# A change to a kernel

A Trainium2 kernel in raw Bass. Each change is traced through the code before it is run; then its result is given, and at the end why.

## The inputs

From the reference program:

~~~python
kernel_name = 'mk_prb_d1_jaxref_r4_77c3dc'
_drawn_inputs = setup_inputs
def setup_inputs(seed: int=0):
    np.random.seed(seed)
    _w = jnp.asarray
    def _L0_attn_setup():
        import jax, jax.numpy as jnp
        import numpy as np
        B, S, DIN, DIM = (1, 1024, 256, 256)
        NH, NKV = (16, 4)
        HD = DIM // NH
        GS = NH // NKV
        key = jax.random.key(seed)
        ks = jax.random.split(key, 5)
        def w(k, shape, fan_in):
            return jax.random.normal(k, shape, jnp.float32) * fan_in ** (-0.5)
        return {'x': jax.random.normal(ks[0], (B, S, DIN), jnp.float32), 'wq': w(ks[1], (DIM, DIN), DIN), 'wk': w(ks[2], (NKV * HD, DIN), DIN), 'wv': w(ks[3], (NKV * HD, DIN), DIN), 'wo': w(ks[4], (DIM, DIM), DIM)}
    _L0_attn_in = _L0_attn_setup()
    def _L0_ffn_setup():
        import jax, jax.numpy as jnp
        import numpy as np
        B, N, D = (4, 1024, 256)
        E, S, F = (16, 64, 512)
        DO = 256
        EPS = 1e-05
        def _layernorm(x, g, b):
            mu = jnp.mean(x, axis=-1, keepdims=True)
            var = jnp.mean(jnp.square(x - mu), axis=-1, keepdims=True)
            return (x - mu) * jax.lax.rsqrt(var + EPS) * g + b
        key = jax.random.key(seed)
        ks = jax.random.split(key, 8)
        d = {'x': jax.random.normal(ks[0], (B, N, D), dtype=jnp.float32), 'norm_g': jnp.ones((D,), jnp.float32), 'norm_b': jnp.zeros((D,), jnp.float32), 'slot_g': jnp.ones((D,), jnp.float32), 'slot_b': jnp.zeros((D,), jnp.float32), 'scale': jnp.ones((1,), jnp.float32), 'slot_embeds': jax.random.normal(ks[1], (E, S, D), jnp.float32) / np.sqrt(D), 'Wg': jax.random.normal(ks[2], (E, D, F), jnp.float32) * np.sqrt(2.0 / (D + F)), 'bg': jnp.zeros((E, F), jnp.float32), 'Wu': jax.random.normal(ks[3], (E, D, F), jnp.float32) * np.sqrt(2.0 / (D + F)), 'bu': jnp.zeros((E, F), jnp.float32), 'Wd': jax.random.normal(ks[4], (E, F, DO), jnp.float32) * np.sqrt(2.0 / (F + DO)), 'bd': jnp.zeros((E, DO), jnp.float32)}
        return d
    _L0_ffn_in = _L0_ffn_setup()
    _d = {'L0_attn_x': _L0_attn_in['x'], 'L0_attn_wq': _L0_attn_in['wq'], 'L0_attn_wk': _L0_attn_in['wk'], 'L0_attn_wv': _L0_attn_in['wv'], 'L0_attn_wo': _L0_attn_in['wo'], 'L0_ffn_norm_g': _L0_ffn_in['norm_g'], 'L0_ffn_norm_b': _L0_ffn_in['norm_b'], 'L0_ffn_slot_g': _L0_ffn_in['slot_g'], 'L0_ffn_slot_b': _L0_ffn_in['slot_b'], 'L0_ffn_scale': _L0_ffn_in['scale'], 'L0_ffn_slot_embeds': _L0_ffn_in['slot_embeds'], 'L0_ffn_Wg': _L0_ffn_in['Wg'], 'L0_ffn_bg': _L0_ffn_in['bg'], 'L0_ffn_Wu': _L0_ffn_in['Wu'], 'L0_ffn_bu': _L0_ffn_in['bu'], 'L0_ffn_Wd': _L0_ffn_in['Wd'], 'L0_ffn_bd': _L0_ffn_in['bd']}
    _x0 = _d['L0_attn_x']
    _d['L0_attn_x'] = jax.random.normal(jax.random.fold_in(jax.random.key(seed), 1), (4, 2048, 256), dtype=_x0.dtype)
    del _x0
    return _d
def setup_inputs(seed=0):
    import zlib
    import numpy as np
    out = dict(_drawn_inputs(seed))
    spreads = {'L0_ffn_norm_g': (1.0, 0.2),
     'L0_ffn_norm_b': (0.0, 0.1),
     'L0_ffn_slot_g': (1.0, 0.2),
     'L0_ffn_slot_b': (0.0, 0.1),
     'L0_ffn_bg': (0.0, 0.1),
     'L0_ffn_bu': (0.0, 0.1),
     'L0_ffn_bd': (0.0, 0.1)}
    factors = {}
    for name, (base, spread) in spreads.items():
        noise = np.random.default_rng([zlib.crc32(name.encode()), seed]).standard_normal(out[name].shape)
        drawn = base * np.exp(spread * noise) if base else spread * noise
        out[name] = jnp.asarray(drawn.astype(out[name].dtype))
    for name, factor in factors.items():
        out[name] = (out[name] * factor).astype(out[name].dtype)
    return out
~~~

## The kernel

This version passes the check below. Parts that the changes do not touch are left out, as marked.

~~~python
from contextlib import ExitStack
import concourse.bass as bass
from concourse import mybir
ALU = mybir.AluOpType
ACT = mybir.ActivationFunctionType
AX = mybir.AxisListType
F32 = mybir.dt.float32
BF16 = mybir.dt.bfloat16
F32R = mybir.dt.float32r
RMAX = bass.bass_isa.ReduceOp.max
P = 128
B, S, D = 4, 2048, 256
NH, NKV, HD = 16, 4, 16
GS = NH // NKV
# ... lines 15 to 20 left out
CH = 512
TPC = CH // P
CPB = S // CH
NCH = TOK // CH
# ... lines 25 to 29 left out
RG = 64
NRG = P // RG
HL = GS // NRG
VW = 32
# ... lines 34 to 42 left out
def wait_apart(eng, sem, value, passed):
    eng.wait_ge(sem, value)
    eng.sem_inc(passed, 1)
def prepare(nc, w, io):
    with ExitStack() as ctx:
# ... lines 48 to 55 left out
        bank = a.ps("bank", [P, 8, 512])
# ... lines 57 to 62 left out
        jobs.append(([(wq[:, m, k * P:(k + 1) * P], P, (k * DK + m) * P) for k in range(DK) for m in range(DK)],
                     w["wqT"][:, :, :].rearrange("p k n -> p (k n)"), P))
        jobs.append(([(wkv[:, k * P:(k + 1) * P], P, k * P) for k in range(DK)],
                     w["wkvT"][:, :, :].rearrange("p k n -> p (k n)"), P))
        jobs.append(([(wo[:, m, k * P:(k + 1) * P], P, (k * DK + m) * P) for k in range(DK) for m in range(DK)],
                     w["woT"][:, :, :].rearrange("p k n -> p (k n)"), P))
        jobs.append(([(bgr[:, f * P:(f + 1) * P], E, f * E) for f in range(F // P)],
                     w["bgT"][:, :, :].rearrange("p f e -> p (f e)"), P))
        jobs.append(([(bur[:, f * P:(f + 1) * P], E, f * E) for f in range(F // P)],
                     w["buT"][:, :, :].rearrange("p f e -> p (f e)"), P))
        jobs.append(([(gb[:, :], 2 * DK, 0)], w["gbT"][:, :], P))
        for k in range(DK):
            for h in range(SB // 4):
                jobs.append(([(se[:, 4 * h + j, k * P:(k + 1) * P], P, j * P) for j in range(4)],
                             w["seTh"][:, k, h * 512:(h + 1) * 512], P))
        with nc.Block() as block:
            @block.sync
            def _(sp):
# ... lines 81 to 92 left out
                for i, v in enumerate(("norm_g", "norm_b")):
# ... lines 94 to 97 left out
            def _(pool):
# ... lines 99 to 106 left out
                tri = w["causal"][:, CH - P:CH]
# ... lines 108 to 114 left out
            def _(dve):
# ... lines 116 to 140 left out
                for i, (parts, dest, _) in enumerate(jobs):
                    dve.wait_ge(turned, i + 1)
                    src = bank[:, i % 8, 0:dest.shape[1]]
                    if i == 0:
                        for k in range(DK):
                            for r in range(NRG):
                                ins = nc.vector.tensor_copy(
                                    w["wqT"][:, k, :].rearrange("p (g d r e) -> p r g e d", g=NKV, d=HD, r=NRG)[:, r],
                                    bank[:, 0, k * D:(k + 1) * D].rearrange("p (g e r d) -> p r g e d", g=NKV, r=NRG,
# ... lines 150 to 160 left out
            def _(pe):
                pe.wait_ge(made, 2)
                pe.wait_ge(loaded, 16 * (NLOAD + 1))
                for i, (parts, dest, _) in enumerate(jobs):
# ... lines 165 to 168 left out
                    for src, rows, col in parts:
                        last = nc.tensor.transpose(bank[:, i % 8, col:col + rows], src, ident[0:rows, 0:rows])
                    last.then_inc(turned, 1)
def project(nc, w, io, scr):
    with ExitStack() as ctx:
        a = Alloc(nc, ctx, "proj")
        passed = a.sem("passed")
# ... lines 176 to 179 left out
        xT = a.sb("xT", [P, 2, DK, CH])
        yT = a.sb("yT", [P, 2, DK, CH])
        part = a.sb("part", [P, 2, 3, 2, CH], F32R)
        vT = a.sb("vT", [64, CH])
        v = a.sb("v", [P, 2, NKV, TPC, VW])
        xTp = a.ps("xTp", [P, DK, CH])
        yTp = a.ps("yTp", [P, DK, CH])
        pj = a.ps("pj", [P, 3, CH])
# ... lines 188 to 203 left out
        rows = lambda s: slice(64, 128) if s == 2 else slice(0, 128)
# ... lines 205 to 213 left out
        with nc.Block() as block:
            @block.sync
            def _(sp):
# ... lines 217 to 220 left out
                def chunk(i, j, q):
                    sp.wait_ge(y_ready, i * TPC + TPC)
                    sp.dma_start(scr["y"][i], y[:, q]).then_inc(out[q], 16)
                    wait_apart(sp, low_ready, 3 * i + 6, passed)
                    for m in range(2):
                        sp.dma_start(scr["q_out"][i, m], part[:, q, m].bitcast(F32)).then_inc(out[q], 16)
                    sp.dma_start(scr["k_out"][i], part[64:128, q, 2].bitcast(F32)).then_inc(out[q], 16)
# ... lines 228 to 237 left out
            def _(dve):
# ... lines 239 to 241 left out
                def stats(r, i, j, q):
# ... lines 243 to 251 left out
                    wait_apart(dve, st_done[r], i * 2 * TPC + TPC, passed)
                    for t in range(TPC):
                        nc.vector.bn_aggr(mv[:, r, q, t, :], st[:, r, t, :]).then_inc(st_done[r], 1)
                def norm(r, i, j, q):
                    src, dst, ready = ((x, xn, xn_ready), (xn, y, y_ready))[r]
# ... lines 257 to 263 left out
                    for t in range(TPC):
                        nc.vector.tensor_scalar(dst[:, q, t], src[:, q, t], mv[:, r, q, t, 0:1],
                                                rs[:, r, q, t:t + 1], ALU.subtract, ALU.mult).then_inc(ready, 1)
                def splits(i, q):
                    for s in range(3):
                        dve.wait_ge(high_ready, 3 * i + s + 1)
                        r = rows(s)
                        nc.vector.tensor_tensor(part[r, q, s, 1, :], pj[r, s, :], part[r, q, s, 0, :].bitcast(F32),
# ... lines 272 to 288 left out
            def _(pool):
                def roots(r, i, q):
                    wait_apart(pool, st_done[r], i * 2 * TPC + 2 * TPC, passed)
# ... lines 292 to 305 left out
            def _(act):
# ... lines 307 to 320 left out
                def step(i, j, q):
# ... lines 322 to 324 left out
                    for s in range(3):
                        r = rows(s)
                        act.wait_ge(pj_ready, 3 * i + s + 1)
                        if s == 2:
                            act.wait_ge(vp_ready, i + 1)
                            nc.scalar.copy(vT[:, :], pj[0:64, 2, :]).then_inc(vT_ready, 1)
                        nc.scalar.copy(part[r, q, s, 0, :], pj[r, s, :]).then_inc(high_ready, 1)
                    if not known(i) or i + 1 <= LAST:
                        x_turned(i + 1, j + q, 1 - q)
                    for k in range(DK):
                        act.wait_ge(yT_ready, DK * (i + 2) + k + 1)
                        nc.scalar.activation(yT[:, q, k, :], yTp[:, k, :], ACT.Identity,
                                             scale=w["gbT"][:, k:k + 1],
                                             bias=w["gbT"][:, DK + k:DK + k + 1]).then_inc(yT_kept, 1)
                x_turned(0, 0, 0)
                steps(step, act)
                values(LAST, LAST % 2)
            @block.tensor
            def _(pe):
                def turn_x(i, q):
                    pe.wait_ge(xn_ready, i * TPC + 3 * TPC)
                    for k in range(DK):
                        pe.wait_ge(xT_kept, DK * i + k + 1)
                        for t in range(TPC):
                            last = nc.tensor.transpose(xTp[:, k, t * P:(t + 1) * P], xn[:, q, t, k * P:(k + 1) * P],
                                                       idn[:])
                        last.then_inc(xT_ready, 1)
                def turn_y(i, q):
                    pe.wait_ge(y_ready, i * TPC + TPC)
                    for k in range(DK):
                        pe.wait_ge(yT_kept, DK * i + k + 1)
                        for t in range(TPC):
                            last = nc.tensor.transpose(yTp[:, k, t * P:(t + 1) * P], y[:, q, t, k * P:(k + 1) * P],
                                                       idn[:])
                        last.then_inc(yT_ready, 1)
                def products(i, q):
                    pe.wait_ge(xT_kept, DK * i + 2 * DK)
                    for s in range(3):
                        pe.wait_ge(low_ready, 3 * i + s + 1)
                        for k in range(DK):
                            lhsT = w["wqT"][:, k, s * P:(s + 1) * P] if s < 2 else w["wkvT"][:, k, :]
                            last = nc.tensor.matmul(pj[:, s, :], lhsT, xT[:, q, k, :], start=(k == 0),
                                                    stop=(k == DK - 1))
                        last.then_inc(pj_ready, 1)
                def turn_v(i):
                    pe.wait_ge(v_ready, i + 1)
                    wait_apart(pe, vT_ready, i + 1, passed)
                    for t in range(TPC):
                        last = nc.tensor.transpose(vp[:, t, 0:64], vT[:, t * P:(t + 1) * P], idn[0:64, 0:64])
                    last.then_inc(vp_ready, 1)
                def step(i, j, q):
                    if not known(i) or i >= 1:
                        turn_v(i - 1)
                    products(i, q)
                    if not known(i) or i + 1 <= LAST:
                        turn_x(i + 1, 1 - q)
                    turn_y(i, q)
                turn_x(0, 0)
                steps(step, pe)
                turn_v(LAST)
def attend(nc, w, scr):
    def chunk_units(c):
        full = [(c, kb) for kb in range(TPC * c)]
        diag = [(c, TPC * c + i) for i in range(TPC)]
        if c == 0:
            return [diag[i] for i in (0, 3, 1, 2)]
        n = len(full) + TPC
        at = [(2 * i + 1) * n // (2 * TPC) for i in range(TPC)]
        rest = iter(full)
        return [diag[at.index(k)] if k in at else next(rest) for k in range(n)]
    UNITS = [u for c in range(CPB) for u in chunk_units(c)]
    NU = len(UNITS)
    NBG = B * NKV
    STEPS = NBG * NU
# ... lines 399 to 407 stand in the diff
        return [next(diag) if k in at else next(full) for k in range(n)]
    MAXES = [x for c in range(CPB) for pair in zip(chunk_maxes(c, 1), chunk_maxes(c, 0)) for x in pair]
    NM = len(MAXES)
# ... lines 411 to 417 stand in the diff
    NPR = 4
    FIRST_LOADS = {0: 1, 16: 2, 56: 3}
    first = [u for u in range(NU) if u == 0 or UNITS[u - 1][0] != UNITS[u][0]]
    final = [u for u in range(NU) if u == NU - 1 or UNITS[u + 1][0] != UNITS[u][0]]
    on_diag = [u for u, (c, kb) in enumerate(UNITS) if kb >= TPC * c]
    last_max = [max(n for n, x in enumerate(MAXES) if x[0] == c) + 1 for c in range(CPB)]
    ALL_STEPS = range(-LEAD, STEPS + C_LAG + 1)
    def unit(n):
        c, kb = UNITS[n % NU]
        return n // NU, c, kb, max(0, kb - TPC * c) * P
    def maxes_of(s):
        lo = MPS * (s + LEAD)
        return [k for k in range(lo, lo + MPS) if k < NBG * NM]
    def m_events(s):
        lo, hi = MPS * (s + LEAD), MPS * (s + LEAD + 1)
        return [(bg, c) for bg in range(NBG) for c in range(CPB) if lo < bg * NM + last_max[c] <= hi]
    def c_events(s, lag):
        n = s - lag
        return [(n // NU, UNITS[n % NU][0])] if 0 <= n < STEPS and n % NU in final else []
    def program(s):
        xs = [("x", k) for k in maxes_of(s)]
        ev = [("m",) + e for e in m_events(s - M_LAG)] + [("c",) + e for e in c_events(s, C_LAG)]
        if not 0 <= s < STEPS:
            st = [None] * GS
        else:
            st = [("s", s, h) for h in range(GS)]
        av = [("a", s - AV_LAG)] if 0 <= s - AV_LAG < STEPS else []
# ... lines 445 to 453 stand in the diff
        passed = a.sem("passed")
        qs = a.sb("qs", [P, NKV, CPB, HL * CH], F32R)
        ks = a.sb("ks", [P, NKV, S], F32R)
        v = a.sb("v", [P, NKV, TPB, VW])
        pr = a.sb("pr", [P, NPR, GS, CH])
        junk = a.sb("junk", [P, 2, CH], BF16)
        mx = a.sb("mx", [P, 2, ROWS, CPB])
        nm = a.sb("nm", [P, ROWS])
        nml = a.sb("nml", [P, NRG, 2, HL * TPC], F32R)
        mrow = a.sb("mrow", [2 * ROWS, CPB, P], F32R)
        cT = a.sb("cT", [P, 2, CH])
        rz = a.sb("rz", [P, TPC, GS])
        cn = a.sb("cn", [P, CPB, TPC, GS * HD])
        ring = a.ps("ring", [P, NBANK, CH])
        acc = a.ps("acc", [P, CH])
        sem = a.sem
        loaded = [sem(f"loaded{g}") for g in range(NKV)]
        zeroed = [sem(f"zeroed{g}") for g in range(NKV)]
        m_rows = [sem(f"m_rows{c}") for c in range(CPB)]
        c_out = [sem(f"c_out{c}") for c in range(CPB)]
        ones_set = [sem(f"ones_set{g}") for g in range(NKV)]
        nm_max = sem("nm_max")
        (sT_ready, exp_done, mask_done, pv_done, mb_ready, mb_used, m_step, nm_ready,
         cT_ready, rz_ready) = (
            sem(n) for n in ("sT_ready", "exp_done", "mask_done", "pv_done", "mb_ready",
# ... lines 479 to 491 stand in the diff
                def load(b, g):
                    for j in range(len(Q_PART)):
                        for rg in range(NRG):
                            r = slice(RG * rg + HD * j, RG * rg + HD * (j + 1))
                            if b == 0 and HD * j >= 32:
                                sp.wait_ge(zeroed[g], 2 * NRG)
                            sp.dma_start(qs[r, g].bitcast(F32), scr["q_in"][b, Q_PART[j], g, rg]).then_inc(loaded[g], 16)
                            sp.dma_start(ks[r, g].bitcast(F32), scr["k_in"][b, K_PART[j], g]).then_inc(loaded[g], 16)
                    sp.dma_start(v[:, g].rearrange("p (c t) w -> p c (t w)", c=CPB),
                                 scr["v_in"][b, :, g]).then_inc(loaded[g], 16)
                def load_first(g):
                    load(0, g)
                    for rg in range(NRG):
                        for hl in range(2):
                            row = RG * rg + KR + hl
                            sp.dma_start(ks[row:row + 1, g, :].bitcast(F32),
                                         w["ones"][0:S // 64, :].bitcast(F32)).then_inc(ones_set[g], 16)
                load_first(0)
                for s in ALL_STEPS:
                    if s in FIRST_LOADS:
                        load_first(FIRST_LOADS[s])
                    for e in program(s):
                        if e[0] == "m":
                            _, bg, c = e
                            sp.wait_ge(mb_used, turn[e] + 1)
                            for rg in range(NRG):
                                row = RG * rg + KR
                                sp.dma_start(qs[row:row + 2, bg % NKV, c, :].bitcast(F32),
                                             mrow[rg * ROWS:(rg + 1) * ROWS, c, :].bitcast(F32)).then_inc(m_rows[c], 16)
                        elif e[0] == "c":
                            _, bg, c = e
                            g = bg % NKV
                            sp.wait_ge(mb_used, turn[e] + 1)
                            sp.dma_start(scr["ctx_out"][bg // NKV, c, :, :, g * GS * HD:(g + 1) * GS * HD],
                                         cn[:, c]).then_inc(c_out[c], 16)
                    bg = (s - AV_LAG) // NU
                    if s >= NU and (s - AV_LAG) % NU == 0 and bg + NKV - 1 < NBG:
                        sp.wait_ge(pv_done, bg * NU)
                        load((bg - 1) // NKV + 1, (bg - 1) % NKV)
                for c in range(CPB):
                    sp.wait_ge(c_out[c], 16 * NBG)
            @block.gpsimd
            def _(pool):
                for g in range(1, NKV):
                    for rg in range(NRG):
                        r = slice(RG * rg + 32, RG * (rg + 1))
                        nc.gpsimd.memset(qs[r, g].bitcast(F32), 0.0).then_inc(zeroed[g], 1)
                        nc.gpsimd.memset(ks[r, g].bitcast(F32), 0.0).then_inc(zeroed[g], 1)
                for g in range(1, NKV):
                    pool.wait_ge(zeroed[g], 2 * NRG)
                for s in ALL_STEPS:
                    if 0 <= s < STEPS and s % NU in on_diag:
                        bg, c, kb, off = unit(s)
                        wait_apart(pool, exp_done, GS * s + GS, passed)
                        blk = pr[:, s % NPR, :, off:off + P]
                        nc.gpsimd.affine_select(out=blk, in_=blk, compare_op=ALU.is_ge, fill=0.0, base=0,
                                                pattern=[[0, GS], [1, P]],
                                                channel_multiplier=-1).then_inc(mask_done, 1)
                    for bg, c in m_events(s):
                        m = bg * CPB + c
                        if m >= 1:
                            pool.wait_ge(mb_ready, turn["m", (m - 1) // CPB, (m - 1) % CPB] + 1)
                        pool.wait_ge(nm_max, m + 1)
                        by_group = nm[:].rearrange("p (r x) -> p r x", r=NRG)
                        nc.gpsimd.tensor_copy(nml[:, :, 0, :], by_group).then_inc(m_step, 1)
                        pool.wait_ge(m_step, m + 1)
                        nc.gpsimd.tensor_tensor(nml[:, :, 1, :], by_group, nml[:, :, 0, :].bitcast(F32),
                                                ALU.subtract).then_inc(nm_ready, 1)
            @block.scalar
            def _(act):
                for s in ALL_STEPS:
                    if 0 <= s < STEPS:
                        bg, c, kb, off = unit(s)
                        if s >= NPR:
# ... lines 566 to 572 stand in the diff
                        act.wait_ge(pv_done, s - AV_LAG + 1)
                        if m >= 2:
                            act.wait_ge(rz_ready, m - 1)
                        nc.scalar.copy(cT[:, c % 2, :], acc[:, :]).then_inc(cT_ready, 1)
            @block.vector
            def _(dve):
                for rg in range(NRG):
# ... lines 580 to 614 stand in the diff
                            dve.wait_ge(rz_ready, bg * CPB + c + 1)
                            if bg >= 1:
                                dve.wait_ge(c_out[c], 16 * bg)
                            nc.vector.tensor_tensor(cn[:, c].rearrange("p t (h d) -> p t h d", h=GS),
# ... lines 619 to 631 stand in the diff
                    for e in program(s):
                        if e[0] == "s":
                            _, n, h = e
                            bg, c, kb, off = unit(n)
                            g, rg, hf = bg % NKV, h % NRG, h // NRG
                            if h == 0 and n % NU in first:
                                if bg < NKV and c == 0:
                                    pe.wait_ge(ones_set[g], 16 * 2 * NRG)
# ... lines 640 to 646 stand in the diff
                            k = e[1]
                            bg, (c, h, t, j) = k // NM, MAXES[k % NM]
                            g = bg % NKV
                            if k % NM == 0:
                                pe.wait_ge(loaded[g], 16 * NLD * (bg // NKV + 1))
                            wait_bank(pe, e)
# ... lines 653 to 665 stand in the diff
                            _, bg, c = e
# ... lines 667 to 673 stand in the diff
                            n = e[1]
                            bg, c, kb, off = unit(n)
                            pe.wait_ge(exp_done, GS * n + GS)
                            if n % NU in on_diag:
                                pe.wait_ge(mask_done, bg * len(on_diag) + on_diag.index(n % NU) + 1)
                            if n % NU in first and bg + c > 0:
                                pe.wait_ge(cT_ready, bg * CPB + c)
                            for h in range(GS):
                                last = nc.tensor.matmul(acc[VW * h:VW * (h + 1), off:CH], v[:, bg % NKV, kb, :],
                                                        pr[:, n % NPR, h, off:CH], start=(n % NU in first),
                                                        stop=(n % NU in final), skip_group_check=True)
                            last.then_inc(pv_done, 1)
def dispatch(nc, w, scr):
    HB = SB // 2
    with ExitStack() as ctx:
        a = Alloc(nc, ctx, "dis")
        passed = a.sem("passed")
        yT = a.sb("yT", [P, 2, DK, CH])
        yTh, yTl = a.sb("yTh", [P, CPB, DK, CH], F32R), a.sb("yTl", [P, CPB, DK, CH], F32R)
        y = a.sb("y", [P, TPB, D + 2])
        lg = a.sb("lg", [P, TPB, NS])
        e1 = a.sb("e1", [P, 2, NS])
        nr = a.sb("nr", [P, TPB])
        zr = a.sb("zr", [P, TPB])
        cm = a.sb("cm", [P, NS])
        ca = a.sb("ca", [P, NS])
        rz = a.sb("rz", [P, SB])
        sl = a.sb("sl", [P, HB, D])
        slT = a.sb("slT", [P, HB, DK, P])
        lp = a.ps("lp", [P, 4, 512])
        dp = a.ps("dp", [P, 4, 512])
        sem = a.sem
        yT_in = [sem(f"yT_in{c}") for c in range(CPB)]
        y_in = [sem(f"y_in{c}") for c in range(CPB)]
        e_out0, e_out1, z_out, s_out = (sem(n) for n in ("e_out0", "e_out1", "z_out", "s_out"))
        e_out = [e_out0, e_out1]
        (ones_set, lp_ready, lg_ready, nr_ready, cm_done, ca_ready, e1_ready, d_ready, rz_ready, sl_ready, slT_ready, slT_kept) = (
            sem(n) for n in ("ones_set", "lp_ready", "lg_ready", "nr_ready", "cm_done", "ca_ready", "e1_ready",
                             "d_ready", "rz_ready", "sl_ready", "slT_ready",
                             "slT_kept"))
        sub_v, sub_p = sem("sub_v"), sem("sub_p")
        yT_high, yT_split = sem("yT_high"), sem("yT_split")
        d_free = sem("d_free")
        credits = [(slT_kept, DK * SB), (ca_ready, 2), (e_out0, 16), (e_out1, 16),
                   (z_out, 16), (s_out, 16 * 2 * SB), (lg_ready, 2), (sub_p, TPB), (sub_v, TPB), (d_free, 1)]
        bank = lambda s: (lp if s < HB else dp)[:, s % HB, :]
        with nc.Block() as block:
            @block.sync
            def _(sp):
                for s, n in credits:
                    sp.sem_inc(s, n)
                def slots_out(b):
                    for s in range(SB):
                        sp.wait_ge(slT_kept, DK * (b * SB + SB + s + 1))
                        for k in range(DK):
                            sp.dma_start(scr["slot_out"][b, s, k],
                                         slT[:, s % HB, k, :].rearrange("p (e j) -> p e j", e=2)).then_inc(s_out, 16)
                def load_y(b, c, first):
                    if not first:
                        sp.wait_ge(d_free, 2 * TPB * (b - 1) + TPB + TPC * c + TPC + 1)
                    sp.dma_start(y[:, TPC * c:TPC * (c + 1), 0:D], scr["y_in"][b, c]).then_inc(y_in[c], 16)
                def batch(b, first):
                    for c in range(CPB):
                        if not (first and c < 2):
                            sp.wait_ge(yT_split, b * CPB + c - 1)
                        sp.dma_start(yT[:, c % 2], scr["yT_in"][b, c]).then_inc(yT_in[c], 16)
                    for c in range(CPB):
                        load_y(b, c, first)
                    if not first:
                        slots_out(b - 1)
                    for t in range(TPB):
                        sp.wait_ge(e1_ready, b * TPB + t + 1)
                        sp.dma_start(scr["e1"][b, t], e1[:, t % 2]).then_inc(e_out[t % 2], 16)
                    sp.dma_start(scr["zr"][b], zr[:, :]).then_inc(z_out, 16)
                batch(0, True)
# ... lines 749 to 756 left out
            def _(act):
                with act.Fori(0, B) as b:
# ... lines 759 to 777 left out
                    for s in range(SB):
# ... lines 779 to 783 left out
                        for k in range(DK):
                            nc.scalar.activation(slT[:, s % HB, k, :], bank(s)[:, k * P:(k + 1) * P], ACT.Identity,
# ... lines 786 to 788 left out
            def _(dve):
                nc.vector.memset(y[:, :, D:D + 2], 1.0).then_inc(ones_set, 1)
                def less_max(b, hf, t):
                    h = slice(hf * 512, (hf + 1) * 512)
# ... lines 793 to 795 left out
                def slots(b, hf):
                    for s in range(hf * HB, (hf + 1) * HB):
# ... lines 798 to 801 left out
                        nc.vector.reciprocal(rz[:, s:s + 1], bank(s)[:, D:D + 1]).then_inc(rz_ready, 1)
# ... lines 803 to 805 left out
                        nc.vector.tensor_scalar(sl[:, s % HB, :], bank(s)[:, 0:D], rz[:, s:s + 1], None,
                                                ALU.mult).then_inc(sl_ready, 1)
                with dve.Fori(0, B) as b:
                    for t in range(TPB):
# ... lines 810 to 812 left out
                        nc.vector.tensor_reduce(nr[:, t:t + 1], lg[:, t, :], AX.X, ALU.max,
                                                negate=True).then_inc(nr_ready, 1)
# ... lines 815 to 825 left out
            def _(pool):
                with pool.Fori(0, B) as b:
                    pool.wait_ge(lg_ready, b * TPB + 2)
                    for c in range(CPB):
                        wait_apart(pool, yT_in[c], 16 * b + 16, passed)
                        nc.gpsimd.tensor_copy(yTh[:, c], yT[:, c % 2]).then_inc(yT_high, 1)
                        pool.wait_ge(yT_high, b * CPB + c + 1)
# ... lines 833 to 835 left out
                    for hf in range(2):
                        h = slice(hf * 512, (hf + 1) * 512)
                        pool.wait_ge(sub_p, (b + 1) * TPB + hf * (TPB // 2))
                        wait_apart(pool, cm_done, b * TPB + TPB, passed)
# ... lines 840 to 846 left out
            def _(pe):
                pe.wait_ge(ones_set, 1)
                with pe.Fori(0, B) as b:
                    pe.wait_ge(slT_kept, DK * (b * SB + HB))
                    for t in range(TPB):
                        if t % TPC == 0:
                            pe.wait_ge(yT_split, b * CPB + t // TPC + 1)
                        pe.wait_ge(lg_ready, b * TPB + t + 1)
                        for h in range(2):
                            for k in range(DK):
                                for lhs, rhs in ((yTh, "seTh"), (yTh, "seTl"), (yTl, "seTh")):
                                    last = nc.tensor.matmul(lp[:, 2 * (t % 2) + h, :],
                                                            lhs[:, t // TPC, k, (t % TPC) * P:(t % TPC + 1) * P],
                                                            w[rhs][:, k, h * 512:(h + 1) * 512],
                                                            start=(k == 0 and lhs is yTh and rhs == "seTh"),
                                                            stop=(k == DK - 1 and lhs is yTl))
                        last.then_inc(lp_ready, 1)
                    pe.wait_ge(lg_ready, b * TPB + TPB + 2)
                    pe.wait_ge(slT_kept, DK * (b * SB + SB))
                    for c in range(CPB):
                        pe.wait_ge(y_in[c], 16 * b + 16)
                    def turn(hf):
                        for s in range(hf * HB, (hf + 1) * HB):
                            pe.wait_ge(sl_ready, b * SB + s + 1)
                            for k in range(DK):
                                last = nc.tensor.transpose(bank(s)[:, k * P:(k + 1) * P], sl[:, s % HB, k * P:(k + 1) * P],
                                                           w["ident"][:])
                            last.then_inc(slT_ready, 1)
                    for hf in range(2):
                        for t in range(TPB):
                            if hf and t == 5:
                                turn(0)
                            pe.wait_ge(d_ready, (2 * b + hf) * TPB + t + 1)
                            for s in range(HB):
                                last = nc.tensor.matmul(bank(hf * HB + s)[:, 0:D + 1],
                                                        lg[:, t, (hf * HB + s) * P:(hf * HB + s + 1) * P],
                                                        y[:, t, 0:D + 1], start=(t == 0), stop=(t == TPB - 1))
                            last.then_inc(d_free, 1)
                    turn(1)
def experts(nc, w, io, scr):
    FB = F // P
    RB = B * SL // P
    NB = 4
    NGU, NDN = 3, 2
    with ExitStack() as ctx:
        a = Alloc(nc, ctx, "exp")
        wg, wu = a.sb("wg", [P, NB, DK, F]), a.sb("wu", [P, NB, DK, F])
        wd = a.sb("wd", [P, NB, FB, D])
# ... lines 895 to 908 left out
        with nc.Block() as block:
            @block.sync
            def _(sp):
                def load_gu(e):
# ... lines 913 to 915 left out
                    for dst, src in ((sl[:, q], scr["slot_in"][e]), (wg[:, q], io["Wg"][e]), (wu[:, q], io["Wu"][e])):
                        sp.dma_start(dst, src).then_inc(gu_in[q], 16)
                def load_down(e):
# ... lines 919 to 922 left out
                    for dst, src in ((wd[:, q], io["Wd"][e]), (bd[:, q], io["bd"][e].partition_broadcast(P))):
                        sp.dma_start(dst, src).then_inc(down_in[q], 16)
                def store(e):
                    sp.wait_ge(eo_ready, RB * (e + 1))
                    for b in range(B):
                        r = slice(SL * (b % 2), SL * (b % 2) + SL)
# ... lines 929 to 973 left out
            def _(pe):
                def gate_up(e):
                    q = e % NB
                    pe.wait_ge(gu_in[q], 16 * NGU * (e // NB + 1))
                    for half in range(FB // 2):
                        if e >= 1:
                            pe.wait_ge(h_ready, FB * (e - 1) + 2 * half + 2)
                        for f in (2 * half, 2 * half + 1):
                            for dst, wt in ((gp, wg), (up, wu)):
                                for k in range(DK):
                                    last = nc.tensor.matmul(dst[:, f, :], wt[:, q, k, f * P:(f + 1) * P], sl[:, q, k, :],
                                                            start=(k == 0), stop=(k == DK - 1))
                        last.then_inc(gu_ready, 1)
                def down(e):
# ... lines 988 to 991 left out
                    for r in range(RB):
                        for f in range(FB):
                            last = nc.tensor.matmul(op[:, e % 2, r, :], h[:, e % 2, f, r * P:(r + 1) * P],
                                                    wd[:, e % NB, f, :], start=(f == 0), stop=(f == FB - 1))
                    last.then_inc(o_ready, 1)
# ... lines 997 to 1001 left out
def combine(nc, w, io, scr):
    NB = 4
    with ExitStack() as ctx:
# ... lines 1005 to 1014 left out
        part = a.sb("part", [P, 2, D])
# ... lines 1016 to 1030 left out
        with nc.Block() as block:
# ... lines 1032 to 1071 left out
            def _(dve):
                with dve.Fori(0, B) as b:
                    for t in range(TPB + 1):
# ... lines 1075 to 1094 left out
                        if t > 0:
# ... lines 1096 to 1099 left out
                            nc.vector.scalar_tensor_tensor(out=part[:, q, :], in0=mp[:, q, 0:D],
# ... lines 1101 to 1104 left out
                            nc.vector.tensor_tensor(o[:, q, :], part[:, q, :], mp[:, q, D:2 * D],
# ... lines 1106 to 1118 left out
            def _(pe):
                pe.wait_ge(wo_split, 1)
                with pe.Fori(0, B) as b:
                    for t in range(TPB + 1):
                        if t < TPB:
# ... lines 1124 to 1131 left out
                            for k in range(DK):
                                last = nc.tensor.transpose(tp[:, q, 2, k * P:(k + 1) * P], c[:, t % NB, k * P:(k + 1) * P],
                                                           w["ident"][:])
                            last.then_inc(turned, 1)
                        if t > 0:
# ... lines 1137 to 1142 left out
                            for k in range(DK):
                                for lhs, rhs in ((ch, woh), (ch, wol), (cl, woh)):
                                    nc.tensor.matmul(mp[:, q, D:2 * D], lhs[:, q, k, :], rhs[:, k, :],
                                                     start=(k == 0 and rhs is woh and lhs is ch),
                                                     stop=(k == DK - 1 and lhs is cl))
                            pe.wait_ge(e1l_kept, n + 3)
                            for s in range(SB):
                                for lhs, rhs in ((e1h, eoh), (e1h, eol), (e1l, eoh)):
                                    last = nc.tensor.matmul(mp[:, q, 0:D], lhs[:, q, s, :], rhs[:, b, s, :],
                                                            start=(s == 0 and rhs is eoh and lhs is e1h),
                                                            stop=(s == SB - 1 and lhs is e1l))
                            last.then_inc(m_ready, 1)
def block_kernel(nc, x, wq, wk, wv, wo, norm_g, norm_b, slot_g, slot_b, scale, slot_embeds,
                 Wg, bg, Wu, bu, Wd, bd, out):
    def dram(name, shape, dt=F32):
        return nc.dram_tensor(name, shape, dt, kind="Internal").ap()
    q_d = dram("q_parts", [2, NCH, D, CH])
# ... lines 1160 to 1162 left out
    yT_d = dram("y_cols", [NCH, P, DK, CH])
# ... lines 1164 to 1177 left out
    scr = {
        "q_out": q_d.rearrange("a i (m p) t -> i m p a t", p=P),
        "q_in": q_d.rearrange("a (b c) (g d r e) t -> b a g r d c (e t)", g=NKV, d=HD, r=NRG, b=B),
        "k_out": k_d.rearrange("a p (i t) -> i p a t", t=CH),
# ... lines 1182 to 1194 left out
    with ExitStack() as ctx:
        a = Alloc(nc, ctx, "w")
        w = {
            "ident": a.sb("ident", [P, P]), "causal": a.sb("causal", [P, CH]),
# ... lines 1199 to 1213 left out
def kernel(**inputs):
# ... lines 1215 to 1220 left out
    for name in _INS:
        a = _np.ascontiguousarray(inputs[name])
        arrays[f"in_{name}_dram"] = a
        args.append(nc.dram_tensor(f"in_{name}_dram", a.shape, _mybir.dt.from_np(a.dtype), kind="ExternalInput").ap())
    for i, (shape, dtype) in enumerate(_OUTS):
        dt = _mybir.dt.from_np(_np.dtype(dtype))
        args.append(nc.dram_tensor(f"out_{i}_dram", shape, dt, kind="ExternalOutput").ap())
# ... lines 1228 to 1231 left out
~~~

## The check

Each version is built for the chip and then run in the instruction-level simulator with its race detector on. The run must end, and the outputs must be finite and agree with the reference within bounds. A version can fail by a data race, a semaphore race, a deadlock, NaN or inf, wrong values, a read of memory that it has not written, or a refusal by the build. The simulator fills memory that was never written with NaN and refuses most reads of bytes that still belong to an earlier tile.

## Change 1, to the kernel above

~~~diff
--- before.py
+++ after.py
@@ -399,9 +399,7 @@
     def chunk_maxes(c, rg):
         heads = [h for h in range(GS) if h % NRG == rg]
         full = [(c, h, t, j) for t in range(TPC) for h in heads for j in range(c)]
-        diag = [(c, h, t, c) for t in (3, 0, 2, 1) for h in heads]
-        if rg == 0:
-            diag = diag[len(diag) // 2:] + diag[:len(diag) // 2]
+        diag = [(c, h, t, c) for h in heads for t in ((1, 3, 2, 0), (1, 3, 0, 2))[rg]]
         n = len(full) + len(diag)
         at = {(2 * i + 1) * n // (2 * len(diag)) for i in range(len(diag))}
         full, diag = iter(full), iter(diag)
@@ -411,7 +409,7 @@
     MPS = NM // NU
     NBANK = 7
     LEAD = 22
-    M_LAG = 2
+    M_LAG = 3
     AV_LAG = 2
     C_LAG = 4
     ROWS = GS * TPC
@@ -445,9 +443,33 @@
         xs = xs + [None] * (MPS - len(xs))
         out = [st[0], xs[0], st[1], xs[1]] + ev + [xs[2], st[2], st[3], xs[3]] + av
         return [e for e in out if e]
+    def width(e):
+        if e[0] == "s":
+            return CH - unit(e[1])[3]
+        if e[0] == "x":
+            c, h, t, j = MAXES[e[1] % NM]
+            return CH if j < c else (t + 1) * P
+        return P if e[0] == "m" else CH
+    def place(fills):
+        held = [[None] * (CH // P) for _ in range(NBANK)]
+        where, before, part, taken = {}, {}, [], 0
+        for n, e in enumerate(fills):
+            need = width(e) // P
+            part = [p for p in part if n - p[2] <= NEAR]
+            spot = next((p for p in part if CH // P - p[1] >= need), None)
+            if spot is None:
+                spot = [taken % NBANK, 0, n]
+                part = [p for p in part if p[0] != spot[0]] + [spot]
+                taken += 1
+            bank, q, _ = spot
+            where[e] = bank, q * P
+            before[e] = {x for x in held[bank][q:q + need] if x}
+            held[bank][q:q + need] = [e] * need
+            spot[1] += need
+        return where, before
+    NEAR = 4
     fills = [e for s in ALL_STEPS for e in program(s) if e[0] != "a"]
-    bank_of = {e: n % NBANK for n, e in enumerate(fills)}
-    before = {e: fills[n - NBANK] for n, e in enumerate(fills) if n >= NBANK}
+    where, before = place(fills)
     turn = {e: n for n, e in enumerate(e for e in fills if e[0] != "s")}
     with ExitStack() as ctx:
         a = Alloc(nc, ctx, "att")
@@ -479,13 +501,15 @@
                              "mb_used", "m_step", "nm_ready", "cT_ready", "rz_ready"))
         NLD = NRG * (len(Q_PART) + len(K_PART)) + 1
         def wait_bank(pe, e):
-            if e in before:
-                kind = before[e][0]
-                if kind == "s":
-                    _, n, h = before[e]
-                    pe.wait_ge(exp_done, GS * n + h + 1)
-                else:
-                    pe.wait_ge(mb_used, turn[before[e]] + 1)
+            exps = [GS * x[1] + x[2] + 1 for x in before[e] if x[0] == "s"]
+            rest = [turn[x] + 1 for x in before[e] if x[0] != "s"]
+            if exps:
+                pe.wait_ge(exp_done, max(exps))
+            if rest:
+                pe.wait_ge(mb_used, max(rest))
+        def spot(e, rows=slice(0, P)):
+            bank, col = where[e]
+            return ring[rows, bank, col:col + width(e)]
         with nc.Block() as block:
             @block.sync
             def _(sp):
@@ -566,7 +590,7 @@
                             act.wait_ge(pv_done, s - NPR + 1)
                         for h in range(GS):
                             act.wait_ge(sT_ready, GS * s + h + 1)
-                            nc.scalar.activation(pr[:, s % NPR, h, off:CH], ring[:, bank_of["s", s, h], off:CH],
+                            nc.scalar.activation(pr[:, s % NPR, h, off:CH], spot(("s", s, h)),
                                                  ACT.Exp, scale=float(HD) ** -0.5).then_inc(exp_done, 1)
                     for bg, c in c_events(s, AV_LAG):
                         m = bg * CPB + c
@@ -580,35 +604,47 @@
                     r = slice(RG * rg + 32, RG * (rg + 1))
                     nc.vector.memset(qs[r, 0].bitcast(F32), 0.0).then_inc(zeroed[0], 1)
                     nc.vector.memset(ks[r, 0].bitcast(F32), 0.0).then_inc(zeroed[0], 1)
+                def row_maxes(s):
+                    for bg, c in m_events(s):
+                        m = bg * CPB + c
+                        dve.wait_ge(mb_used, turn["x", maxes_of(s)[-1]] + 1)
+                        if m >= 1:
+                            dve.wait_ge(nm_ready, m)
+                        nc.vector.tensor_reduce(nm[:], mx[:, c % 2, :, 0:c + 1], AX.X, ALU.max,
+                                                negate=True).then_inc(nm_max, 1)
                 for s in ALL_STEPS:
+                    if not maxes_of(s):
+                        row_maxes(s - 1)
                     for e in program(s):
                         if e[0] in ("s", "a"):
                             continue
-                        n, bank = turn[e], bank_of[e]
+                        n = turn[e]
                         if e[0] == "x":
                             c, h, t, j = MAXES[e[1] % NM]
                             r = (h % NRG * HL + h // NRG) * TPC + t
                             dst = mx[:, c % 2, r, j:j + 1]
                             if j < c:
                                 dve.wait_ge(mb_ready, n + 1)
-                                nc.vector.tensor_reduce(dst, ring[:, bank, :], AX.X, ALU.max).then_inc(mb_used, 1)
+                                nc.vector.tensor_reduce(dst, spot(e), AX.X, ALU.max).then_inc(mb_used, 1)
                             else:
                                 wd = (t + 1) * P
                                 if n >= 2:
                                     dve.wait_ge(mb_used, n - 1)
                                 wait_apart(dve, mb_ready, n + 1, passed)
-                                nc.vector.tensor_tensor_reduce(junk[:, h % 2, 0:wd], ring[:, bank, 0:wd],
+                                nc.vector.tensor_tensor_reduce(junk[:, h % 2, 0:wd], spot(e),
                                                                w["causal"][:, CH - wd:CH], 1.0, LOW, ALU.add, ALU.max,
                                                                dst).then_inc(mb_used, 1)
+                            if e[1] == maxes_of(s)[0]:
+                                row_maxes(s - 1)
                         elif e[0] == "m":
                             _, bg, c = e
                             dve.wait_ge(mb_ready, n + 1)
                             if bg >= 1:
                                 dve.wait_ge(m_rows[c], 16 * NRG * bg)
-                            nc.vector.tensor_copy(mrow[:, c, :], ring[0:2 * ROWS, bank, 0:P]).then_inc(mb_used, 1)
+                            nc.vector.tensor_copy(mrow[:, c, :], spot(e, slice(0, 2 * ROWS))).then_inc(mb_used, 1)
                         else:
                             _, bg, c = e
-                            ct = ring[:, bank, :].rearrange("p (t h w) -> p t h w", t=TPC, h=GS)
+                            ct = spot(e).rearrange("p (t h w) -> p t h w", t=TPC, h=GS)
                             dve.wait_ge(mb_ready, n + 1)
                             dve.wait_ge(mb_used, n)
                             nc.vector.reciprocal(rz[:, :, :], ct[:, :, :, HD]).then_inc(rz_ready, 1)
@@ -619,13 +655,6 @@
                                                     ct[:, :, :, 0:HD],
                                                     rz[:, :, :].unsqueeze(3).to_broadcast([P, TPC, GS, HD]),
                                                     ALU.mult).then_inc(mb_used, 1)
-                    for bg, c in m_events(s):
-                        m = bg * CPB + c
-                        dve.wait_ge(mb_used, turn["x", maxes_of(s)[-1]] + 1)
-                        if m >= 1:
-                            dve.wait_ge(nm_ready, m)
-                        nc.vector.tensor_reduce(nm[:], mx[:, c % 2, :, 0:c + 1], AX.X, ALU.max,
-                                                negate=True).then_inc(nm_max, 1)
             @block.tensor
             def _(pe):
                 for s in ALL_STEPS:
@@ -640,7 +669,7 @@
                                 pe.wait_ge(m_rows[c], 16 * NRG * (bg + 1))
                             wait_bank(pe, e)
                             r = slice(RG * rg, RG * (rg + 1))
-                            nc.tensor.matmul(ring[:, bank_of[e], off:CH], ks[r, g, kb * P:(kb + 1) * P],
+                            nc.tensor.matmul(spot(e), ks[r, g, kb * P:(kb + 1) * P],
                                              qs[r, g, c, hf * CH + off:(hf + 1) * CH],
                                              start=True, stop=True).then_inc(sT_ready, 1)
                         elif e[0] == "x":
@@ -653,13 +682,13 @@
                             r = slice(RG * (h % NRG), RG * (h % NRG) + KR)
                             q0 = h // NRG * CH + t * P
                             wd = CH if j < c else (t + 1) * P
-                            nc.tensor.matmul(ring[:, bank_of[e], 0:wd], qs[r, g, c, q0:q0 + P],
+                            nc.tensor.matmul(spot(e), qs[r, g, c, q0:q0 + P],
                                              ks[r, g, j * CH:j * CH + wd], start=True, stop=True).then_inc(mb_ready, 1)
                         elif e[0] == "m":
                             _, bg, c = e
                             wait_bank(pe, e)
                             pe.wait_ge(nm_ready, bg * CPB + c + 1)
-                            nc.tensor.transpose(ring[0:2 * ROWS, bank_of[e], 0:P],
+                            nc.tensor.transpose(spot(e, slice(0, 2 * ROWS)),
                                                 nml[:].rearrange("p r a x -> p (r a x)").bitcast(F32),
                                                 w["ident"][:]).then_inc(mb_ready, 1)
                         elif e[0] == "c":
@@ -667,7 +696,7 @@
                             wait_bank(pe, e)
                             pe.wait_ge(cT_ready, bg * CPB + c + 1)
                             for t in range(TPC):
-                                last = nc.tensor.transpose(ring[:, bank_of[e], t * P:(t + 1) * P],
+                                last = nc.tensor.transpose(spot(e)[:, t * P:(t + 1) * P],
                                                            cT[:, c % 2, t * P:(t + 1) * P], w["ident"][:])
                             last.then_inc(mb_ready, 1)
                         else:
~~~

### Trace

1. The diff, hunk by hunk.
 - `chunk_maxes`: the order of the diagonal row maxima changes to `(1,3,2,0)` or `(1,3,0,2)` per head.
 - `M_LAG` goes from 2 to 3.
 - `width`, `place`, `NEAR = 4`: `where` and `before` replace `bank_of` and the one-entry `before`. This touches the 7 banks of `ring`, now in 128-column quarters.
 - `wait_bank` waits on `exp_done` and/or `mb_used` for the overlapped tenants. `spot(e)` gives bank, column and width.
 - ScalarE's exp reads `spot`.
 - VectorE's readers use `spot`. `row_maxes` now runs after the first "x" of the next step, not at the end of its own step. It touches `mx`, `nm`, `nm_max`, `nm_ready` and `mb_used`.
 - The four kinds of TensorE fill write `spot`.

2. Shapes. Maxima per (chunk, rg): `full` has 4·2·c entries and `diag` has 2·4 = 8, as before. Over both groups a chunk has 16(c+1), so NM = 16+32+48+64 = 160. NU = 4+8+12+16 = 40 and MPS = 4. Both tuples hold t = 0..3 once, so every `mx` row is still written.
 For "x" with j == c the width is (t+1)·P = `wd`, matching the causal slice. For "s" it is CH-off, matching the `pr` and `qs` slices. For "m" it is 128 columns on 32 rows, matching 2·2·8 = 32 transposed columns. For "c" it is 512, which the rearrange into (t h w) needs. All spots stay within one 512-column bank.

3. Does `row_maxes` still come at the right time? Chunk ends fall at k = 16, 48, 96, 160, all multiples of 4, so a step never mixes chunks. Chunk 0 of bg 0 ends at step -19. The reduce runs in step -18 after its first "x", which writes the other half of `mx` (parity c%2), so nothing it reads is replaced. `mb_used >= turn[last x]+1` covers its inputs. At s = -22, `m_events(-23)` asks for a value in (-4, 0], and the least is 16: empty. After the last maxima, `if not maxes_of(s)` makes the call at the top of the step. Each event is called once.

4. Is the reuse of `mx` ordered now that the first "x" precedes the `nm_ready` wait? The tightest case is chunk 3 ending at step s0, chunk 0 of the next bg using s0+1..s0+4, and chunk 1 writing parity 1 at s0+5. TensorE's "m" for chunk 3 sits in s0+3 and waits `nm_ready`, which follows `nm_max`. The "x" at s0+5 is issued after it, and VectorE waits that fill's `mb_ready`. This closes.

5. Does M_LAG 3 leave time for `m_rows`? Chunk 3 of bg 0 ends at step 39-22 = 17, its "m" is at 20, and its first unit is step 24. Chunk 0: end -19, "m" at -16, use at 0. A cycle would need VectorE to wait on something behind "m": VectorE issues the reduce in s0+1 and TensorE asks for it in s0+3. GpSimd's mask for s0 needs only `exp_done` of s0. No cycle appears.
 `junk`: the zip alternates h odd and h even, so the same half comes back two "x" later, and the wait `mb_used >= n-1` covers turn n-2. That holds.

6. By bytes, is `before` complete? `held[bank][q:q+need]` names the last tenant of each quarter, and both `exp_done` and `mb_used` rise in fill order, so the maximum of each suffices. A bank is retaken only after seven takings, so no fill waits on itself or a later fill. Overlapping bytes are guarded.

7. Are the banks guarded too? The Trainium skill (PSUM) says that two different engines on the same bank and quadrant collide even at disjoint columns, and that guarding must go by bank × quadrant. Run the first fills. At s = -22 the program has only "x" entries 0..3. MAXES for chunk 0 starts with rg 1, then rg 0, each with t = 1.
 - n = 0: width 256, `part` empty, `spot = [0, 0, 0]`, columns 0:256 of bank 0.
 - n = 1: width 256, need 2; `CH // P - 2 >= 2` holds and n - 0 <= 4, so bank 0, columns 256:512.
 - n = 2: t = 3, width 512, bank 1. n = 3: bank 2.
 For n = 1, `before[e]` is empty, because quarters 2 and 3 were `None`. `wait_bank` issues nothing.

8. What then orders fill 1 against fill 0's reader? TensorE does `matmul(spot(e), ...).then_inc(mb_ready, 1)` for fill 0, which lets VectorE start `tensor_tensor_reduce(junk..., spot(e), ...)` on bank 0, 0:256, all 128 partitions. TensorE goes straight on to write bank 0, 256:512, all 128 partitions. TensorE's only candidates are `loaded[0]`, taken once at k = 0, and the empty `wait_bank`. No `mb_used` wait stands between. VectorE waits `mb_ready >= 1`, not 2. The read of fill 0 and the write of fill 1 on one bank are unordered. The old placement gave fills 0 and 1 different banks and waited for the whole bank's reader before reuse.

9. Is this only an edge case? A middle case: a diagonal score with off = 384 has width 128, and a following fill of up to 384 columns within 4 joins its bank. ScalarE's exp reads the first while TensorE writes the second. With one "s" and one "x" in a bank, ScalarE and VectorE can also read it together. A retaken bank has the same gap: a new 128-column tenant waits only on quarter 0, though quarters 1 to 3 may still be read.

10. Do the two TensorE writes matter as well? Fill 0 uses contraction rows from 64 (rg 1) and fill 1 rows from 0 (rg 0), which are different row tiles. The Trainium skill (PSUM) says that two TensorE writes from different row tiles into one bank collide. Fills 0 and 1 are back to back into bank 0. Accumulation bits are harmless: each "x" and "s" is a single `start=True, stop=True` matmul, and clearing bits leaves data.

11. Does the unchanged code keep to banks? `gate_up` waits `FB * (e - 1) + 2 * half + 2`, so both f blocks of a half are consumed before it writes, and it increments once per half. `combine` fills both halves of `mp[:, q]` before one increment. In `project`, VectorE reads `pj` only after ScalarE's copy. The printed code orders whole banks, and the new placement departs from that.

12. Weighing. Shapes, semaphores, the moved reduce and the byte overlaps all close. The open fault is met at the first two fills of `attend`: a TensorE write and a VectorE read share bank 0 with nothing between them. Values would be right if only bytes counted, so the remaining doubt is whether disjoint columns are let through. The forecast is an unordered pair on a PSUM bank.

Verdict before the run: it fails with a data race (chance of passing: 36 in 100).

### Result

The version failed with a data race.

~~~text
PsumBankConflict: PSUM bank conflict (core 0): PE WRITE(att_ring) and the earlier PE WRITE(att_ring) both use PSUM bank 0, partitions 0-31, and nothing orders them: the earlier instruction is PE instruction #452 and engine PE is only synchronized with PE instructions through #451. PSUM collision: two Tensor Engine matmuls from different row tiles (stationary operands at SBUF partitions 64 and 0, tiling mode 64x128) write the same PSUM bank quadrant (partitions 0-127 and 0-127) without ordering. The PE array runs different row tiles of one tiling mode concurrently; on trn2 this is NRT error 1004 (PSUM_COLLISION) at 4 or more fp32 columns per matmul and silently wrong sums at 1-2 columns.
Prior Instruction I-17089 :  PE Matmult wait:S[att_loaded0]>=208 out=[dt.float32@att_ring_set:[[3584, 128], [1, 256]]] in=[dt.float32r@att_ks_set+524288:[[8192, 48], [1, 256]], dt.float32r@att_qs_set+1048704:[[16384, 48], [1, 128]]] start_tensor_calc=True stop_tensor_calc=True tile_size=(64, 128) tile_position=(64, 0)  update:S[att_mb_ready]++1
Current Instruction I-17090 :  PE Matmult out=[dt.float32@att_ring_set+256:[[3584, 128], [1, 256]]] in=[dt.float32r@att_ks_set:[[8192, 48], [1, 256]], dt.float32r@att_qs_set+128:[[16384, 48], [1, 128]]] start_tensor_calc=True stop_tensor_calc=True tile_size=(64, 128) tile_position=(0, 0)  update:S[att_mb_ready]++1
~~~

## Trying a fix

Step 10 found it: the writes to columns 0:256 and 256:512 of bank 0, from partitions 64 and 0, are fills 0 and 1. `before[e]` must name every tenant of the bank, so `wait_bank` also covers steps 8 and 9.

~~~diff
--- before.py
+++ after.py
@@ -464,5 +464,5 @@
             bank, q, _ = spot
             where[e] = bank, q * P
-            before[e] = {x for x in held[bank][q:q + need] if x}
+            before[e] = {x for x in held[bank] if x}
             held[bank][q:q + need] = [e] * need
             spot[1] += need
~~~

Each fill now waits for the readers of all tenants still listed in its bank; replaced tenants were waited for by their replacers. Write and read alternate in every bank, across row tiles and across ScalarE and VectorE. Packing, `M_LAG` and the moved `row_maxes` stay. The risk is a deadlock, since TensorE may wait on the reader of the fill just issued, but that reader needs only earlier TensorE work. A hidden fault elsewhere remains possible, yet a pass is likely. Chance of passing: 86 in 100.

The patched version passed the check.

The run confirms that the whole-bank `before` closes the reported pair and brings no deadlock; the patched version was not run on a chip. It cures the fault. While each reader waits only for its own fill, each tenant's reader has to be waited for, because all these fills share the quadrant of partitions 0 to 31. The word "must" holds only for readers of that kind: tenants of one row tile and one reading engine could also be written first if their readers waited for the last write. The price of the patch is that a co-tenant is now written only after the earlier tenants of its bank have been read.

## Why change 1 failed

The rule, in the Trainium skill (PSUM) and in the message alike, goes by bank and quadrant: matmuls from different row tiles of one tiling mode may not write one bank quadrant unordered, and disjoint columns do not help. `place` looks only at width and nearness, never at the row tile.

Before the change, `bank_of` gave each fill a whole bank, and the fill seven earlier had to be read first.

The fault is real on a chip: for writes of 256 columns both sources give error 1004.

The trace in hindsight. The forecast of a data race on a PSUM bank was right. Step 10 names the reported pair, and step 7 supplies the placement and the empty `before`.

Step 12 is incomplete. The "TensorE write and a VectorE read" that it names are a real unordered pair, but it leaves out the two TensorE writes of step 10, and the checker stopped at those.

The pair of step 8 and the retaking gap of step 9 are real by the printed code, though no run reported them. The patched version has neither, through its whole-bank `before`.

Step 12's doubt about disjoint columns is settled for two row tiles: they are not let through. Step 11 rests partly on left-out lines of `combine` and `experts`.

To carry over. When a change packs several matmul outputs by free columns into one PSUM bank on a shared 32-partition quadrant, check that tenants of one tiling mode use the same row tile or are ordered, that no reader can overlap a co-tenant's write or another engine's read, and that a reused bank waits for every old tenant's reader.
